# A change to a kernel

A Trainium2 kernel in raw Bass. Each change is traced through the code before it is run; then its result is given, and at the end why.

## The inputs

From the reference program:

~~~python
kernel_name = 'mk_xattn_ffn_d1_seqx_r4_3b9cda'
~~~

The reference program's inputs, by name, type and shape:

~~~text
x: float32 [8, 256, 512]
ctx_2048: float32 [8, 256, 512]
mask_Bx1x2048_fk1: float32 [8, 1, 512]
L0_xattn_Wq: float32 [256, 256]
L0_xattn_bq: float32 [256]
L0_xattn_Wk: float32 [256, 256]
L0_xattn_bk: float32 [256]
L0_xattn_Wv: float32 [256, 256]
L0_xattn_bv: float32 [256]
L0_ffn_router_w: float32 [8, 512]
L0_ffn_shared_gate: float32 [352, 512]
L0_ffn_shared_up: float32 [352, 512]
L0_ffn_shared_down: float32 [512, 352]
L0_ffn_w_gate: float32 [8, 352, 512]
L0_ffn_w_up: float32 [8, 352, 512]
L0_ffn_w_down: float32 [8, 512, 352]
~~~

## The kernel

This version passes the check below. Parts that the changes do not touch are left out, as marked.

~~~python
import concourse.bass as bass
from concourse import mybir
from contextlib import ExitStack
F32 = mybir.dt.float32
BF = mybir.dt.bfloat16
HF = mybir.dt.float16
U32 = mybir.dt.uint32
I32 = mybir.dt.int32
ALU = mybir.AluOpType
ACT = mybir.ActivationFunctionType
AX = mybir.AxisListType
B = 8
T = 512
NU = 16
NG = 32
NE = 8
NTILE = 39
# ... lines 18 to 26 stand in the diff
    def __init__(self):
        self.items = []
    def at(self, when, emit):
        self.items.append((when, len(self.items), emit))
    def run(self, eng):
        for _, _, emit in sorted(self.items, key=lambda x: x[:2]):
            emit(eng)
class Chain:
    def __init__(self, sem):
        self.sem, self.n = sem, 0
    def step(self, eng, ins):
        ins.then_inc(self.sem, 1)
# ... lines 39 to 48 stand in the diff
    stack = ExitStack()
    with stack:
        def sb(name, shape, dt):
            return stack.enter_context(nc.sbuf_tensor(name, shape, dt))
        def sem(name):
            return stack.enter_context(nc.semaphore(name))
        X = sb("X", [128, 16, T], F32)
        ident = sb("ident", [128, 128], F32)
        identb = sb("identb", [128, 128], BF)
        SW = sb("SW", [128, 4384], F32)
        sgw = SW[:, 0:1440].rearrange("p (k i) -> p k i", k=4)
        suw = SW[:, 1440:2848].rearrange("p (k i) -> p k i", k=4)
        sdw = SW[:, 2848:4384].rearrange("p (k i) -> p k i", k=3)
        YB0 = sb("YB0", [128, 8, T], BF)
        BIG = sb("BIG", [128, 8, 4352], BF)
        big = BIG[:, :, :].rearrange("p e n -> p (e n)")
# ... lines 65 to 70 stand in the diff
        E = sb("E", [128, 4, 4, T], F32)
        CT = sb("CT", [128, 2, 2, T], F32)
        XN = sb("XN", [128, 2, 2, T], F32)
        WP = sb("WP", [128, 3072], F32)
        WQ = WP[:, 0:1536].rearrange("p (a b c) -> p a b c", a=3, b=2)
        PT = WP[:, 1536:2560].bitcast(HF).rearrange("p (a b c) -> p a b c", a=2, b=2)
        ML = sb("ML", [128, 2, 4, T], F32)
        MB, U, A = ML[:, 0, 0:2, :], ML[:, 0, 2:4, :], ML[:, 1, 0:2, :]
        RB, T1 = ML[:, 1, 2, :], ML[:, 1, 3, :]
        bvB = sb("bvB", [128, 256], F32)
        bqkc = sb("bqkc", [128, 4], F32)
# ... lines 82 to 90 stand in the diff
        NT = sb("NT", [8, 2, T], HF)
        SM = sb("SM", [128, 32], F32)
        RC = sb("RC", [128, 32], F32)
        ST6 = sb("ST6", [128, 4, 6], F32)
        MV = sb("MV", [128, 4, 2], F32)
        VE = sb("VE", [128, 4], F32)
        R0 = sb("R0", [128, 4], F32)
        RT = sb("RT", [128, 4], F32)
        RR = sb("RR", [128, 2, 4], F32)
        NMR = sb("NMR", [128, 2, 4], F32)
        iotai = sb("iotai", [128, NTILE], I32)
        iotaf = sb("iotaf", [128, NTILE], F32)
        rev8 = sb("rev8", [128, 8], F32)
# ... lines 104 to 106 left out
        PS = stack.enter_context(nc.psum_tensor("PS", [128, 8, T], F32))
        AVB = 7
        ef = E[:, :, :, :].rearrange("p a b c -> p (a b c)")
# ... lines 110 to 114 left out
        Y = [CT[:, :, :, :].rearrange("p a b n -> p (a b) n"), XN[:, :, :, :].rearrange("p a b n -> p (a b) n")]
# ... lines 116 to 120 left out
        at = [2944]
# ... lines 122 to 130 left out
        LG = table([T], rows=8)
# ... lines 132 to 142 left out
        rv = rev8[:, :].rearrange("p (o a) -> p o a", o=1).broadcast_to([128, 4, 8])
        cf = CT[:, :, :, :].rearrange("p a b n -> p (a b n)").bitcast(BF)
        xf = XN[:, :, :, :].rearrange("p a b n -> p (a b n)").bitcast(BF)
        XS = [cf[:, 1024 * i:1024 * i + 1024].rearrange("p (a n) -> p a n", a=2) for i in range(2)]
        XT = [cf[:, 2048 + 1024 * i:3072 + 1024 * i].rearrange("p (k n) -> p k n", k=4) for i in range(2)]
        YS = [xf[:, 1024 * i:1024 * i + 1024].rearrange("p (a n) -> p a n", a=2) for i in range(2)]
        HT = [xf[:, 2048 + 768 * i:2816 + 768 * i].rearrange("p (k n) -> p k n", k=3) for i in range(2)]
        HE = E[:, 2, 0, 0:384].bitcast(BF).rearrange("p (a n) -> p a n", a=2)
        GB = E[:, 0, 0:4, :].rearrange("p a t -> p (a t)").bitcast(BF).rearrange("p (a t) -> p a t", a=8)
        def qb(u):
            return (u % 3 - 1) % 3
        s = {n: sem(n) for n in (
# ... lines 155 to 163 stand in the diff
        s_pw = [sem(f"pw{i}") for i in range(2)]
# ... lines 165 to 170 stand in the diff
        pe, act, dve, pool, sp = (Queue() for _ in range(5))
        dch, pch = Chain(s["dch"]), Chain(s["pch"])
        ring, mring = [], []
        for g in range(NG):
            for st in range(4):
                for jj in range(2):
                    ring.append((g / 2 + (st + .5 * jj) * IT, ("x", g, st, jj)))
                    for a in range(2):
# ... lines 179 to 187 stand in the diff
        yi = {name: i for i, (_, name) in enumerate(mring)}
        when_at = {name: t for t, name in ring + mring}
        NRING, NMX = len(ring), len(mring)
        def slot(name):
            return 3 + 2 * (zi[name] % 2)
        def take_slot(e, name):
            if zi[name] >= 2:
                e.wait_ge(s["rc"], zi[name] - 1)
        def take_bank(e, name):
            if yi[name] >= 3:
                e.wait_ge(s["mc"], yi[name] - 2)
# ... lines 199 to 222 left out
            def f(e):
                if i == 0:
                    e.wait_ge(s["fz"], 1)
                e.dma_start(xs[256 * i:256 * i + 256].rearrange("(a p) t -> p a t", p=128), YB0[:, 0:2, :])\
                    .then_inc(s["fill"], 16)
# ... lines 228 to 230 left out
        def load_tm(e):
            m8 = mask.rearrange("b (c t) -> b c t", t=32)
            for b in range(B):
                e.dma_start(TM[:, b, :], m8[b:b + 1].broadcast_to([8, 16, 32])).then_inc(s["tm"], 16)
        sp.at(0.3, load_tm)
        for b in range(2, B):
            sp.at(2 * b - 6 + .02, load_x(b))
# ... lines 238 to 241 left out
        sp.at(10.02, load_shared)
        sp.at(-20, sp_setup)
        def load_expert(i):
            def emit(e):
                e.dma_start(BIG[:, i, :], we[i]).then_inc(s["we"], 16)
# ... lines 247 to 255 stand in the diff
            e.affine_select(out=identh, in_=identh, compare_op=ALU.not_equal, fill=1.0, base=0,
                            pattern=[[-1, 128]], channel_multiplier=1).then_inc(s["id"], 1)
            e.memset(ident[:, :], 0.0).then_inc(s["id"], 1)
            e.wait_ge(s["id"], 3)
            e.affine_select(out=ident[:, :], in_=ident[:, :], compare_op=ALU.not_equal, fill=1.0, base=0,
                            pattern=[[-1, 128]], channel_multiplier=1).then_inc(s["id"], 1)
            e.memset(identb[:, :], 0.0).then_inc(s["id"], 1)
            e.wait_ge(s["id"], 5)
            e.affine_select(out=identb[:, :], in_=identb[:, :], compare_op=ALU.not_equal, fill=1.0, base=0,
                            pattern=[[-1, 128]], channel_multiplier=1).then_inc(s["id"], 1)
            e.iota(iotai[:, :], [[1, NTILE]], base=0, channel_multiplier=0).then_inc(s["id"], 1)
            e.wait_ge(s["id"], 7)
            e.tensor_copy(iotaf[:, :], iotai[:, :]).then_inc(s["id"], 1)
            e.wait_ge(s["id"], 8)
            e.tensor_scalar(rev8[:, :], iotaf[:, 0:8], -1.0, 8.0, ALU.mult, ALU.add).then_inc(s["id"], 1)
# ... lines 271 to 273 left out
        def aux_store(e):
            e.wait_ge(s["ax"], 1)
            def q_row(r, p, k):
                e.dma_start(auxq[:, r, :].rearrange("b (c t) -> b c t", t=32), ZP[:, p, k, :]).then_inc(s["axw"], 16)
            def k_row(r, p):
                e.dma_start(auxk[:, r, :].rearrange("b (c t) -> b c t", t=32), ZP[:, p, 2, :]).then_inc(s["axw"], 16)
# ... lines 280 to 285 left out
            k_row(3, 0)
            k_row(4, 1)
            e.dma_start(auxk[:, 0:2, :].rearrange("b r t -> b (r t)"), ef[0:8, 0:512].bitcast(HF))\
                .then_inc(s["axw"], 16)
# ... lines 290 to 295 stand in the diff
            e.wait_ge(s["msk"], 16)
            e.tensor_scalar(Z[:, 0, :], MK[:, :], -1.0, 32000.0, ALU.add, ALU.mult)
            e.tensor_scalar(Z[:, 1, :], MK[:, :], 32000.0, None, ALU.mult)
            dch.step(e, e.tensor_scalar(Z[:, 2, :], MK[:, :], -1.0, 32000.0, ALU.add, ALU.mult))
            dch.step(e, e.tensor_copy(ZP[:, 0, :, :], Z[:, :, :]))
            e.tensor_tensor(ZP[:, 1, :, :], Z[:, :, :], ZP[:, 0, :, :], ALU.subtract).then_inc(s["ax"], 1)
        dve.at(-10.8, dve_aux)
        def norm(n, tA, tP, tB, tN):
            k = 2 if n < 8 else 4
            x0 = 2 * n if n < 8 else 4 * (n - 8)
            def stage_a(e):
# ... lines 307 to 314 left out
                for i in range(k):
                    ins = e.bn_aggr(MV[:, i, :], ST6[:, i, :])
# ... lines 317 to 334 left out
            def normalise(e):
# ... lines 336 to 340 left out
                else:
                    if n >= 10:
                        e.wait_ge(s["gu"], tuse[n - 10] + 1)
                        e.wait_ge(s["ba"], n - 9)
                        e.wait_ge(s["yb"], n - 9)
                    elif n == 8:
                        e.wait_ge(s["mp"], yi["v", 15, 1] + 1)
                        e.wait_ge(s["rp"], zi["k", 15, 1] + 1)
                    else:
                        e.wait_ge(s["rp"], zi["q", 15, 1] + 1)
                    dst = Y[n % 2]
                for i in range(k):
                    ins = e.activation(dst[:, i, :], X[:, x0 + i, :], ACT.Identity,
                                       bias=NMR[:, n % 2, i:i + 1], scale=RR[:, n % 2, i:i + 1])
                ins.then_inc(s["xn"], 1)
            dve.at(tA, stage_a)
            pool.at(tP, stage_p)
# ... lines 358 to 363 stand in the diff
                name = ("qk"[i], w, h)
                cols = slice(256 * h, 256 * h + 256)
                def mm(e):
                    take_slot(e, name)
                    if h == 0:
                        if i == 0:
                            e.wait_ge(s["xn"], b + 1)
                        else:
                            e.wait_ge(s_ct[b % 2], 16 * (b // 2 + 1))
                        if w == 0:
                            e.wait_ge(s["w1"], 16) if i else e.wait_ge(s["w"], 32)
                    for kt in range(2):
                        src = XN[:, b % 2, kt, cols] if i == 0 else CT[:, b % 2, kt, cols]
                        ins = e.matmul(PS[:, slot(name), 0:256], WQ[:, i, kt, 128 * o:128 * o + 128], src,
                                       start=(kt == 0), stop=(kt == 1))
# ... lines 379 to 456 stand in the diff
                e.wait_ge(s_pw[0], 48 * (w + 1))
# ... lines 458 to 475 stand in the diff
                name = ("v", w, j)
                st = 2 * half + j
                bank = yi[name] % 3
                def mm(e):
                    take_bank(e, name)
                    if j == 0:
                        e.wait_ge(s_ct[b % 2], 16 * (b // 2 + 1))
                        if w == 0:
                            e.wait_ge(s["w2"], 16)
                    for kt in range(2):
                        ins = e.matmul(PS[:, bank, 0:256], CT[:, b % 2, kt, 128 * st:128 * st + 128],
                                       WQ[:, 2, kt, :], start=(kt == 0), stop=(kt == 1))
                    ins.then_inc(s["mp"], 1)
# ... lines 489 to 498 left out
                def scale(e):
# ... lines 500 to 506 left out
        def load_ctx(b):
            def emit(e):
                e.wait_ge(s["mp"], yi["v", 2 * b - 3, 1] + 1)
                e.wait_ge(s["rp"], zi["k", 2 * b - 3, 1] + 1)
# ... lines 511 to 514 left out
            sp.at(when_at["v", 2 * b - 3, 1] + .4 * IT, emit)
        def scores_max(g):
            u, j0 = g // 2, 2 * (g % 2)
            for tt in range(4):
                for jj in range(2):
                    for a in range(2):
                        name = ("s", g, tt, jj, a)
# ... lines 522 to 528 stand in the diff
                        def mx(e, tt=tt, jj=jj, a=a, name=name):
                            e.wait_ge(s["mp"], yi[name] + 1)
                            c = 4 * tt + 2 * a + jj
                            e.tensor_reduce(MX[:, g % 2, c:c + 1], PS[:, yi[name] % 3, :], AX.X, ALU.max)\
                                .then_inc(s["mc"], 1)
                        pe.at(when_at[name], mm)
                        dve.at(when_at[name] + DA, mx)
            last = ("s", g, 3, 1, 1)
            def split(e):
                e.wait_ge(s["mc"], yi[last] + 1)
                if g >= 2:
                    e.wait_ge(s["rp"], zi["n", g - 2] + 1)
                top = MX[:, g % 2, :].rearrange("p (t a j) -> p t a j", t=4, a=2)
                p = NMP[:, g % 2, :, :].rearrange("p t (a q j) -> p t a q j", a=2, q=2)
                dch.step(e, e.tensor_scalar(p[:, :, :, 0, :], top, -1 / 32768, None, ALU.mult))
                e.scalar_tensor_tensor(p[:, :, :, 1, :], top, -1 / 32768, p[:, :, :, 0, :], ALU.mult, ALU.subtract)\
                    .then_inc(s["nm"], 1)
# ... lines 546 to 548 left out
            def turn(e):
                take_slot(e, name)
                e.wait_ge(s["nm"], g + 1)
                if g == 0:
                    e.wait_ge(s["id"], 2)
                for tt in range(4):
                    ins = e.transpose(turned[:, 128 * tt:128 * tt + 128], NMP[:, g % 2, tt, :], identh)
                ins.then_inc(s["rp"], 1)
            pe.at(when_at[name], turn)
            def evac(e):
                e.wait_ge(s["rp"], zi[name] + 1)
                if g >= 2:
                    e.wait_ge(s_nl[g % 2], 32 * (g // 2))
                e.activation(NT[:, g % 2, :], turned[:, 0:T], ACT.Copy).then_inc(s["rc"], 1)
# ... lines 563 to 569 stand in the diff
            sp.at(when_at[name] + .3 * IT, place)
        def attend(g):
            u, j0, b = g // 2, 2 * (g % 2), g // 4
            t0 = g / 2
            for st in range(4):
                for jj in range(2):
                    name = ("x", g, st, jj)
                    def mm(e, st=st, jj=jj, name=name):
                        if st == 0 and jj == 0:
                            e.wait_ge(s_nl[g % 2], 32 * (g // 2 + 1))
                        take_slot(e, name)
                        for a in range(2):
                            rows = slice(64 * a, 64 * a + NK)
                            ins = e.matmul(PS[:, slot(name) + a, :],
                                           QK[rows, qb(u), 1, j0 + jj, 128 * st:128 * st + 128],
                                           QK[rows, qb(u), 0, j0 + jj, :], start=True, stop=True)
                        ins.then_inc(s["rp"], 1)
                    pe.at(when_at[name], mm)
                    def ex(e, st=st, jj=jj, name=name):
# ... lines 589 to 594 left out
                        e.activation(E[:, st, 2 * jj:2 * jj + 2, :], PS[:, slot(name):slot(name) + 2, :], ACT.Exp,
                                     scale=1 / 1024).then_inc(s["rc"], 1)
                    act.at(when_at[name] + DA, ex)
                def av(e, st=st):
                    e.wait_ge(s["rc"], zi["x", g, st, 1] + 1)
# ... lines 600 to 606 left out
                    for hh in range(4):
                        ins = e.matmul(PS[32 * hh:32 * hh + 32, AVB, :],
                                       VT[:, b % 2, st, 4 * (g % 4) + hh, :], E[:, st, hh, :],
                                       start=(st == 0), stop=(st == 3))
                    ins.then_inc(s["av"], 1)
                pe.at(t0 + (st + 1.25) * IT, av)
# ... lines 613 to 641 stand in the diff
                if u:
                    e.wait_ge(s["rw"], 16 * u)
                if u == 0:
                    e.wait_ge(s["tm"], 16 * B)
                dch.step(e, e.reciprocal(RC[:, :], SM[:, :]))
                e.tensor_tensor(RC[:, :], RC[:, :], TM[:, b, :], ALU.mult).then_inc(s["rr"], 1)
            dve.at(t0 + 14.9 / 32, recip)
            def spread(e):
# ... lines 650 to 652 left out
                if u:
                    e.wait_ge(s["a"], u)
                e.dma_start(RB[:, :], recs[u].rearrange("(h o c) t -> h o (c t)", o=1, c=16)
                            .broadcast_to([8, 16, T])).then_inc(s["rb"], 16)
# ... lines 657 to 668 stand in the diff
            norm(b, 2 * b - 5 + .70, 2 * b - 5 + .75, 2 * b - 4 + .31, 2 * b - 4 + .40)
# ... lines 670 to 676 stand in the diff
            load_ctx(b)
        for g in range(NG):
            scores_max(g)
            attend(g)
        for u in range(NU):
            finish_unit(u)
        seq = [("T", 0, 0), ("T", 0, 1), ("T", 1, 0), ("G", 0, 2), ("T", 1, 1), ("G", 0, 0), ("T", 2, 0), ("R", 0),
               ("G", 1, 2), ("T", 2, 1), ("T", 3, 0), ("R", 1), ("T", 3, 1), ("G", 2, 2), ("R", 2), ("G", 3, 2), ("R", 3),
# ... lines 685 to 712 left out
        def turn_block(blk, j):
            item = ("T", blk, j)
            pair = 2 * (gi[item] % 2)
            def mm(e):
                if blk == 0 and j == 0:
                    e.wait_ge(s["mc"], NMX)
                    e.wait_ge(s["rc"], NRING)
                    e.wait_ge(s["ave"], NG)
                wait_pair(e, item)
                e.wait_ge(s["xn"], 8 + blk + 1)
                for k in (2 * j, 2 * j + 1):
                    for nt in range(4):
                        ins = e.transpose(PS[:, pair + k % 2, 128 * nt:128 * nt + 128],
                                          Y[blk % 2][:, nt, 128 * k:128 * k + 128], ident[:, :])
                ins.then_inc(s["gu"], 1)
# ... lines 728 to 734 left out
        def shared_gate_up(blk, it):
# ... lines 736 to 738 left out
            def mm(c, k):
                def f(e):
                    if c == 0 and k == 0:
                        wait_pair(e, item)
                        e.wait_ge(s["te"], 2 * (blk + 1))
                        if blk == 0:
                            e.wait_ge(s["sw"], 48)
                    wide = w + 8 if it == 2 and c == 0 else w
                    ins = e.matmul(PS[0:wide, pair + c, :], (sgw, suw)[c][:, k, 128 * it:128 * it + wide],
                                   yT[blk][:, k, :], start=(k == 0), stop=(k == 3))
                    if c == 1 and k == 3:
                        ins.then_inc(s["gu"], 1)
                return f
# ... lines 752 to 796 left out
            def mm(e):
                e.wait_ge(s["lg"], blk + 1)
                if r >= 4:
                    e.wait_ge(s["de"], r - 3)
                for nt in range(4):
                    ins = e.transpose(PS[:, bank, 8 * nt:8 * nt + 8], LG[:, 128 * nt:128 * nt + 128],
                                      ident[0:8, 0:8])
                ins.then_inc(s["dn"], 1)
# ... lines 805 to 809 left out
                e.tensor_copy(LT, PS[:, bank, 0:32].rearrange("p (a b) -> p a b", a=4)).then_inc(s["de"], 1)
                e.wait_ge(s["de"], r + 1)
                dch.step(e, e.tensor_reduce(LM, LT, AX.X, ALU.max))
                e.tensor_tensor(LE, LT, bc(LM), ALU.subtract).then_inc(s["le"], 1)
# ... lines 814 to 832 left out
        def route():
            item = ("C",)
            r = dq[item]
            bank = 4 + r % 4
# ... lines 837 to 839 left out
            def mm(e):
                e.wait_ge(s["M"], 1)
                e.wait_ge(s["tr"], 4)
                if r >= 4:
                    e.wait_ge(s["de"], r - 3)
                m = MM.rearrange("p a b -> p (a b)")
                e.matmul(PS[:, bank, 0:128], tri, m, start=True, stop=True)
                e.matmul(PS[:, bank, 128:256], ones, m, start=True, stop=True).then_inc(s["dn"], 1)
            pe.at(when(item), mm)
            def slots(e):
# ... lines 850 to 853 left out
                e.tensor_copy(TT, PS[:, bank, 128:256].rearrange("p (a b) -> p a b", a=16)).then_inc(s["de"], 1)
                e.wait_ge(s["de"], r + 1)
                def running(src, a, b, n):
                    d = 1
                    while d < n:
# ... lines 859 to 861 left out
                        src = dst
# ... lines 863 to 902 left out
        def shared_down(blk, nt):
            item = ("D", blk, nt)
            r = dq[item]
            bank = 4 + r % 4
            def mm(e):
# ... lines 908 to 917 left out
                for it in range(3):
                    h = HS2[0:96, H2[blk], n] if it == 2 else \
                        HS[:, blk, it, n] if blk < 2 else E[:, 1, 2 * (blk - 2) + it, n]
                    ins = e.matmul(PS[:, bank, :], h, sdw[0:IW[it], it, :], start=(it == 0), stop=(it == 2))
# ... lines 922 to 927 left out
                e.scalar_tensor_tensor(acc, PS[:, bank, :], 0.5, acc, ALU.mult, ALU.add).then_inc(s["de"], 1)
            dve.at(when(item) + .7 * dt_, evac)
        def add_base(blk):
            def f(e):
                e.wait_ge(s["xn"], 8 + blk + 1)
                for nt in range(4):
                    ins = e.tensor_tensor(X[:, 4 * blk + nt, :], X[:, 4 * blk + nt, :], Y[blk % 2][:, nt, :], ALU.add)
                ins.then_inc(s["ba"], 1)
            return f
        def narrow(blk):
            def f(e):
                e.wait_ge(s["xn"], 8 + blk + 1)
                if blk == 0:
                    e.wait_ge(s["fill"], 16 * NP)
                if blk == 2:
                    e.wait_ge(s["pt0"], NU)
# ... lines 944 to 951 stand in the diff
            if q[0] == "T":
                turn_block(q[1], q[2])
            elif q[0] == "G":
                shared_gate_up(q[1], q[2])
# ... lines 956 to 963 left out
        norm(10, 14.80, 14.85, 15.10, when(("T", 0, 1)) + .6 * dt_)
        t0 = when(("G", 0, 0))
        norm(11, t0 + .8 * dt_, t0 + .85 * dt_, t0 + .9 * dt_, when(("G", 1, 2)) + .56 * dt_)
        act.at(when(("T", 0, 1)) + .55 * dt_, narrow(0))
        act.at(when(("T", 1, 1)) + .55 * dt_, narrow(1))
# ... lines 969 to 971 left out
        pool.at(15.2, add_base(1))
        pool.at(t0 + .9 * dt_, add_base(2))
        pool.at(t0 + .95 * dt_, add_base(3))
        def early_expert(i):
# ... lines 976 to 981 stand in the diff
            return f
        for i in range(7):
            pool.at(15.3 if i == 0 else 16.95 + i / 1000 if i < 4 else t0 + (.86 + i / 1000) * dt_, early_expert(i))
        expert, regs = {}, []
        def load_slots(j):
            def f(e):
                if j == 0:
                    e.wait_ge(s["sc"], 16 * 32)
                    e.wait_ge(s["ba"], 3)
                    e.wait_ge(s["yb"], 3)
                    e.wait_ge(s["gu"], tuse[2] + 1)
                if j >= 2:
                    e.wait_ge(s["xt"], j - 1)
                e.dma_start(XS[j % 2], xs[256 * j:256 * j + 256].rearrange("(a p) t -> p a t", p=128))\
                    .then_inc(s_xs[j % 2], 16)
            sp.at(tb + j - 1.5, f)
        def turn_slots(j):
            bank = PS[:, 6, :].bitcast(BF)
            def mm(e):
                e.wait_ge(s_xs[j % 2], 16 * (j // 2 + 1))
                if j == 0:
                    e.wait_ge(s["de"], ndq)
                    e.wait_ge(s["id"], 6)
                else:
                    e.wait_ge(s["xte"], j)
                for k in range(4):
                    for a in range(2):
                        ins = e.transpose(bank[:, 256 * k + 128 * a:256 * k + 128 * a + 128],
                                          XS[j % 2][:, a, 128 * k:128 * k + 128], identb[:, :])
                ins.then_inc(s["xt"], 1)
# ... lines 1012 to 1018 left out
        def gate_up(j, a):
            q = 2 * j + a
            def mm(e):
# ... lines 1022 to 1035 left out
                for c in range(2):
                    for k in range(4):
                        ins = e.matmul(PS[:, 2 * a + c, 0:352], XT[j % 2][:, k, 128 * a:128 * a + 128],
# ... lines 1039 to 1060 left out
        def turn_hidden(j, a):
            q = 2 * j + a
            bank = PS[:, 7, :].bitcast(BF)[:, 0:768].rearrange("p (k a n) -> p k a n", k=3, a=2)
            def mm(e):
                if q == 0:
                    e.wait_ge(s["hp"], 1)
                    e.wait_ge(s["de"], ndq)
                else:
                    e.wait_ge(s["hte"], q)
                e.wait_ge(s["h2"], q + 1)
                for k in range(3):
                    ins = e.transpose(bank[:, k, a, :], HE[:, a, 128 * k:128 * k + 128], identb[:, :])
                ins.then_inc(s["ht"], 1)
# ... lines 1074 to 1085 left out
        def down(j, a):
            r = 2 * j + a
            def mm(e):
                e.wait_ge(s["hte"], r + 1)
                if r >= 2:
                    e.wait_ge(s["de2"], r - 1)
                for it in range(3):
                    ins = e.matmul(PS[:, 4 + a, :], HT[j % 2][:, it, 128 * a:128 * a + 128],
                                   big[:, bass.ds(expert[r] + (2816 + 512 * it), 512)],
                                   start=(it == 0), stop=(it == 2))
                ins.then_inc(s["d2"], 1)
# ... lines 1097 to 1120 left out
        te = tb + NP + 3.0
        def gather(i, c):
            n = 2 * i + c
            def f(e):
                if n == 0:
                    e.wait_ge(s_ys[0], 8 * NP)
                    e.wait_ge(s_ys[1], 8 * NP)
                    e.wait_ge(s["h"], len(hq))
                if n >= 8:
                    e.wait_ge(s["ga"], n - 7)
                e.indirect_dma_start(GB[:, n % 8, :], None, ys,
                                     bass.IndirectOffsetOnAxis(ap=SL[:, c, i:i + 1], axis=0)).then_inc(s_g[n % 8], 16)
# ... lines 1133 to 1203 left out
~~~

## The check

Each version is built for the chip and then run in the instruction-level simulator with its race detector on. The run must end, and the outputs must be finite and agree with the reference within bounds. A version can fail by a data race, a semaphore race, a deadlock, NaN or inf, wrong values, a read of memory that it has not written, or a refusal by the build. The simulator fills memory that was never written with NaN and refuses most reads of bytes that still belong to an earlier tile.

## Change 1, to the kernel above

~~~diff
--- before.py
+++ after.py
@@ -18,9 +18,9 @@
 NP = 20
 NPRE = 3
 NX = 53
-NK = 55
 QP = (0, 1, 0)
 KP = (0, 0, 1)
+NK = 55
 IT = 1 / 8
 IW = (128, 128, 96)
 class Queue:
@@ -39,10 +39,10 @@
         self.n += 1
         eng.wait_ge(self.sem, self.n)
 def xattn_moe(nc, x, ctx, mask, maskc, wqkv, bqk, bv, sg, su, sd, we, out):
-    prt = nc.dram_tensor("scr_parts", (NU, 2, 8, 48, T), HF, kind="Internal").ap()
+    prt = nc.dram_tensor("scr_parts", (NU, 2, 8, NK, T), HF, kind="Internal").ap()
     auxq = nc.dram_tensor("scr_auxq", (B, 5, T), HF, kind="Internal").ap()
     auxk = nc.dram_tensor("scr_auxk", (B, 7, T), HF, kind="Internal").ap()
-    sums = nc.dram_tensor("scr_sums", (NU, 8, T), F32, kind="Internal").ap()
+    usc = nc.dram_tensor("scr_u", (NU, 2, 128, T), F32, kind="Internal").ap()
     recs = nc.dram_tensor("scr_recs", (NU, 128, 32), F32, kind="Internal").ap()
     xs = nc.dram_tensor("scr_xs", (256 * NP, T), BF, kind="Internal").ap()
     ys = nc.dram_tensor("scr_ys", (128 * NTILE, T), BF, kind="Internal").ap()
@@ -65,6 +65,8 @@
         QK = big[:, 0:12288].bitcast(HF).rearrange("p (a b c d) -> p a b c d", a=3, b=2, c=4)
         identh = big[:, 12288:12416].bitcast(HF)
         SQ = big[:, 13312:15360].bitcast(F32).rearrange("p (a t) -> p a t", a=2)
+        SQW = big[:, 15360:17408].bitcast(F32).rearrange("p (i k c) -> p i k c", i=2, k=2)
+        OO = big[:, 17408:17664].bitcast(F32)
         late = big[:, 24576:34816].bitcast(F32)
         VT = late[:, 0:4096].rearrange("p (a b c d) -> p a b c d", a=2, b=4, c=16)
         FB = late[:, 4096:5120].rearrange("p (a t) -> p a t", a=2)
@@ -82,9 +84,10 @@
         smc = sb("smc", [128, 32], F32)
         TM = sb("TM", [128, B, 32], F32)
         zero = sb("zero", [128, 1], F32)
-        PK = sb("PK", [128, 2], F32)
-        RO = sb("RO", [128, 2], F32)
-        PW = sb("PW", [128, 3], F32)
+        few = big[:, 17664:17792].bitcast(F32)
+        SQA = few[:, 0:4].rearrange("p (a k) -> p a k", a=2)
+        NQK, BB, PW, IQ, KN = few[:, 4:8], few[:, 8:12], few[:, 12:16], few[:, 16:18], few[:, 18:20]
+        COL = few[:, 20:36].rearrange("p (a k) -> p a k", a=2)
         mhalf = sb("mhalf", [128, 4], F32)
         MX = sb("MX", [128, 2, 16], F32)
         NMP = sb("NMP", [128, 2, 4, 8], HF)
@@ -155,9 +158,9 @@
             "we", "fill", "fz", "tr", "M", "rt", "sc", "yb", "xt", "xte", "g2", "th2", "h2", "d2", "de2", "ga", "hp", "ht", "hte",
             "w1", "w2", "tm", "fr0", "fr1", "pt0", "pt1",
             "w", "sw", "msk", "ax", "axw", "id", "vt1", "cst", "nm", "av",
-            "rp", "rc", "mp", "mc", "pk", "ro",
+            "rp", "rc", "mp", "mc", "oo", "sw2", "sqa", "bal0", "knd", "krd", "krr", "bal", "axp0", "ua",
             "ave", "vs", "sr", "rr", "rw", "rb", "a", "lnA", "lnP", "lnB", "xn",
-            "dch", "pch", "gu", "te", "th", "h", "lg", "dn", "de", "ba", "y", "le", "rx", "out", "c1")}
+            "dch", "pch", "gu", "te", "th", "h", "lg", "dn", "de", "ba", "y", "le", "rx", "out")}
         s_x = [sem(f"x{i}") for i in range(B)]
         s_ct = [sem(f"ct{i}") for i in range(2)]
         s_mb = [sem(f"mb{i}") for i in range(2)]
@@ -165,6 +168,7 @@
         s_ld = [sem(f"ld{i}") for i in range(3)]
         s_nl = [sem(f"nl{i}") for i in range(2)]
         s_u = [sem(f"u{i}") for i in range(2)]
+        s_ap = [sem(f"axp{i}") for i in "eo"]
         s_ys = [sem(f"ys{i}") for i in range(2)]
         s_xs = [sem(f"xs{i}") for i in range(2)]
         s_g = [sem(f"gth{i}") for i in range(8)]
@@ -179,9 +183,12 @@
                         mring.append((g / 2 - 1 + (st + .1 + .5 * jj + .01 * a) * IT, ("s", g, st, jj, a)))
             ring.append((g / 2 - 1 + 5.75 * IT, ("n", g)))
         for w in range(NU):
-            ring += [(w - 3 + 2.75 * IT, ("q", w, 0)), (w - 3 + 3.75 * IT, ("q", w, 1)),
-                     (w - 3 + 4.75 * IT, ("k", w, 0)), (w - 3 + 6.75 * IT, ("k", w, 1))]
-            mring += [(w - 2 + .75 * IT, ("v", w, 0)), (w - 2 + 7.75 * IT, ("v", w, 1))]
+            ring += [(w - 3 + 3.75 * IT, ("q", w, 0)), (w - 3 + 4.75 * IT, ("q", w, 1)),
+                     (w - 3 + 6.75 * IT, ("k", w, 0)), (w - 3 + 7.75 * IT, ("k", w, 1))]
+            mring += [(w - 2 + .75 * IT, ("v", w, 0)), (w - 2 + 2.75 * IT, ("v", w, 1))]
+        mring.append((-3 + 3.6 * IT, ("w",)))
+        for b in range(B):
+            mring.append((2 * b - 3 + 3.7 * IT if b == 0 else 2 * b - 4 + 5.8 * IT, ("f", b)))
         ring.sort()
         mring.sort()
         zi = {name: i for i, (_, name) in enumerate(ring)}
@@ -247,9 +254,9 @@
             return emit
         def pool_setup(e):
             e.memset(mhalf[:, :], -0.5)
-            e.memset(PW[:, 0:1], -0.25)
-            e.memset(PW[:, 1:2], 0.25)
-            e.memset(PW[:, 2:3], -1.0)
+            e.memset(PW[:, 0:2], -0.25)
+            e.memset(PW[:, 2:4], 0.25)
+            e.memset(OO, 1.0).then_inc(s["oo"], 1)
             e.memset(zero[:, :], 0.0)
             e.memset(identh, 0.0).then_inc(s["id"], 1)
             e.wait_ge(s["id"], 1)
@@ -290,6 +297,19 @@
             e.dma_start(auxk[:, 5:7, :].rearrange("b r t -> b (r t)"), ef[0:8, 512:1024].bitcast(HF))\
                 .then_inc(s["axw"], 16)
         pool.at(-12.5, aux_store)
+        def aux_place(b):
+            def f(e):
+                if b < 2:
+                    e.wait_ge(s["axw"], 10 * 16)
+                for i in range(2):
+                    n = 7 if i else 5
+                    src = (auxq, auxk)[i][b].rearrange("(o r) t -> o r t", o=1).broadcast_to([8, n, T])
+                    for o in range(2):
+                        e.dma_start(prt[2 * b + o, i, :, 48:48 + n, :], src).then_inc(s_ap[b % 2] if b else s["axp0"], 16)
+            return f
+        pool.at(-12.4, aux_place(0))
+        for b in range(1, B):
+            sp.at(-1 + .1 if b == 1 else 2 * b - 4 + .1, aux_place(b))
         def dve_aux(e):
             e.memset(ef[0:8, 0:512].bitcast(HF), 32000.0)
             e.memset(ef[0:8, 512:1024].bitcast(HF), 32768.0)
@@ -358,6 +378,85 @@
             dve.at(tB, stage_b)
             act.at(tN, normalise)
         DA = .2 * IT
+        def weight_norms():
+            name = ("w",)
+            bank = yi[name] % 3
+            def squares(e):
+                e.wait_ge(s["w"], 32)
+                e.activation(SQW[:, 0, :, :], WQ[:, 0, :, :], ACT.Square)
+                e.wait_ge(s["w1"], 16)
+                e.activation(SQW[:, 1, :, :], WQ[:, 1, :, :], ACT.Square).then_inc(s["sw2"], 1)
+            act.at(-15, squares)
+            def mm(e):
+                e.wait_ge(s["sw2"], 1)
+                e.wait_ge(s["oo"], 1)
+                for i in range(2):
+                    for o in range(2):
+                        for kt in range(2):
+                            ins = e.matmul(PS[:, bank, 2 * i + o:2 * i + o + 1], SQW[:, i, kt, 128 * o:128 * o + 128],
+                                           OO[:, 0:1], start=(kt == 0), stop=(kt == 1))
+                ins.then_inc(s["mp"], 1)
+            pe.at(when_at[name], mm)
+            def fetch(e):
+                e.wait_ge(s["mp"], yi[name] + 1)
+                dch.step(e, e.tensor_copy(NQK, PS[:, bank, 0:4]))
+                e.tensor_tensor(BB, bqkc[:, :], bqkc[:, :], ALU.mult)
+                e.tensor_scalar(NQK[:, 0:2], NQK[:, 0:2], 131072.0, None, ALU.mult).then_inc(s["mc"], 1)
+            dve.at(when_at[name] + DA, fetch)
+            def base_q(e):
+                e.wait_ge(s["mc"], yi[name] + 1)
+                pch.step(e, e.tensor_scalar(BB, BB, 512.0, None, ALU.mult))
+                pch.step(e, e.tensor_tensor(IQ, NQK[:, 0:2], BB[:, 0:2], ALU.add))
+                pch.step(e, e.tensor_scalar(IQ, IQ, 1e-30, None, ALU.max))
+                pch.step(e, e.tensor_tensor(IQ, IQ, PW[:, 0:2], ALU.pow))
+                pch.step(e, e.tensor_scalar(IQ, IQ, 8.0, None, ALU.mult))
+            pool.at(when_at[name] + .3 * IT, base_q)
+        def balance(b):
+            name = ("f", b)
+            bank = yi[name] % 3
+            r8, bq, sk, bk = (COL[:, b % 2, 2 * i:2 * i + 2] for i in range(4))
+            def squares(e):
+                e.wait_ge(s_ct[b % 2], 16 * (b // 2 + 1))
+                if b >= 2:
+                    e.wait_ge(s["mp"], yi["f", b - 2] + 1)
+                for kt in range(2):
+                    ins = e.activation(SQ[:, kt, :], CT[:, b % 2, kt, :], ACT.Square,
+                                       accum_out=SQA[:, b % 2, kt:kt + 1])
+                ins.then_inc(s["sqa"], 1)
+            act.at(-14 if b == 0 else when_at[name] - 1.2 * IT, squares)
+            def mm(e):
+                take_bank(e, name)
+                e.wait_ge(s["sqa"], b + 1)
+                for kt in range(2):
+                    ins = e.matmul(PS[:, bank, 0:1], OO, SQA[:, b % 2, kt:kt + 1], start=(kt == 0), stop=(kt == 1))
+                ins.then_inc(s["mp"], 1)
+            pe.at(when_at[name], mm)
+            def fetch(e):
+                e.wait_ge(s["mp"], yi[name] + 1)
+                if b:
+                    e.wait_ge(s["krd"], b)
+                e.tensor_tensor(KN, NQK[:, 2:4], PS[:, bank, 0:1].broadcast_to([128, 2]), ALU.mult)\
+                    .then_inc(s["mc"], 1)
+            dve.at(when_at[name] + DA, fetch)
+            def ratio(e):
+                e.wait_ge(s["mc"], yi[name] + 1)
+                if b >= 2:
+                    e.wait_ge(s["rc"], zi["k", 2 * b - 3, 1] + 1)
+                pch.step(e, e.tensor_tensor(KN, KN, BB[:, 2:4], ALU.add))
+                pch.step(e, e.tensor_scalar(KN, KN, 1e-30, None, ALU.max))
+                pch.step(e, e.tensor_tensor(KN, KN, PW[:, 2:4], ALU.pow))
+                e.tensor_tensor(r8, KN, IQ, ALU.mult).then_inc(s["krd"], 1)
+            pool.at(when_at[name] + .31 * IT, ratio)
+            def invert(e):
+                e.wait_ge(s["krd"], b + 1)
+                e.reciprocal(sk, r8).then_inc(s["krr"], 1)
+            dve.at(when_at[name] + .6 * IT, invert)
+            def columns(e):
+                e.wait_ge(s["krr"], b + 1)
+                e.tensor_tensor(bq, bqkc[:, 0:2], r8, ALU.mult)
+                pch.step(e, e.tensor_scalar(sk, sk, 256.0, None, ALU.mult))
+                e.tensor_tensor(bk, bqkc[:, 2:4], sk, ALU.mult).then_inc(s["bal"], 1)
+            pool.at(when_at[name] + .32 * IT, columns)
         def project_qk(w, i):
             b, o = w // 2, w % 2
             def half(h):
@@ -379,78 +478,42 @@
                     ins.then_inc(s["rp"], 1)
                 pe.at(when_at[name], mm)
                 def evac(e):
-                    if w == 0 and i == 0 and h == 0:
-                        e.wait_ge(s["w"], 32)
-                        e.activation(bqkc[:, 0:2], bqkc[:, 0:2], ACT.Copy, scale=8.0).then_inc(s["c1"], 1)
-                        e.activation(bqkc[:, 2:4], bqkc[:, 2:4], ACT.Copy, scale=32.0).then_inc(s["c1"], 1)
-                        e.wait_ge(s["c1"], 2)
                     e.wait_ge(s["rp"], zi[name] + 1)
+                    e.wait_ge(s["bal"], b + 1)
                     if w and h == 0:
                         e.wait_ge(s["fr%d" % i], w)
                     e.activation(FB[:, i, cols], PS[:, slot(name), 0:256], ACT.Identity,
-                                 bias=bqkc[:, 2 * i + o:2 * i + o + 1], scale=32.0 if i else 8.0).then_inc(s["rc"], 1)
+                                 bias=COL[:, b % 2, 4 * i + 2 + o:4 * i + 3 + o],
+                                 scale=COL[:, b % 2, 4 * i + o:4 * i + o + 1]).then_inc(s["rc"], 1)
                 act.at(when_at[name] + DA, evac)
             half(0)
             half(1)
-        def split_unit(w):
+        def split_part(w, i):
             b = w // 2
-            key = when_at["k", w, 1]
+            name = ("qk"[i], w, 1)
+            chain = pch if w or i else dch
+            t1 = T1[:, :] if w or i else ef[:, 7168:7680]
+            fr, pt = s["fr%d" % i], s["pt%d" % i]
             z = zero[:, 0:1].broadcast_to([128, T])
-            def peak(e):
-                e.wait_ge(s["rc"], zi["k", w, 1] + 1)
+            def split(e):
+                e.wait_ge(s["rc"], zi[name] + 1)
+                e.wait_ge(s_mb[b % 2], 16 * (b // 2 + 1))
+                if w == 0:
+                    e.wait_ge(s["id"], 1)
                 if w:
-                    e.wait_ge(s["ro"], w)
-                else:
-                    e.wait_ge(s["id"], 1)
-                if w == 0:
-                    dch.step(e, e.tensor_tensor(SQ[:, :, :], FB[:, :, :], FB[:, :, :], ALU.mult))
-                    e.tensor_reduce(PK[:, :], SQ[:, :, :], AX.X, ALU.add).then_inc(s["pk"], 1)
-                    return
-                pch.step(e, e.tensor_tensor(SQ[:, :, :], FB[:, :, :], FB[:, :, :], ALU.mult))
-                n = T // 2
-                while n > 1:
-                    pch.step(e, e.tensor_tensor(SQ[:, :, 0:n], SQ[:, :, 0:n], SQ[:, :, n:2 * n], ALU.add))
-                    n //= 2
-                e.tensor_tensor(PK[:, :], SQ[:, :, 0], SQ[:, :, 1], ALU.add).then_inc(s["pk"], 1)
-            (pool if w else dve).at(key + .4 * IT, peak)
-            def balance(e):
-                e.wait_ge(s["pk"], w + 1)
-                if w:
-                    e.wait_ge(s["fr0"], w)
-                    e.wait_ge(s["fr1"], w)
-                pch.step(e, e.tensor_scalar(PK[:, :], PK[:, :], 1e-30, None, ALU.max))
-                pch.step(e, e.tensor_tensor(PK[:, :], PK[:, :], PW[:, 0:2], ALU.pow))
-                pch.step(e, e.tensor_tensor(RO[:, 0:1], PK[:, 0:1], PK[:, 1:2], ALU.mult))
-                pch.step(e, e.tensor_tensor(PK[:, 0:1], RO[:, 0:1], PW[:, 2:3], ALU.pow))
-                pch.step(e, e.tensor_tensor(PK[:, 1:2], RO[:, 0:1], PK[:, 0:1], ALU.mult))
-                pch.step(e, e.tensor_scalar(PK[:, 1:2], PK[:, 1:2], -1.0, 2.0, ALU.mult, ALU.add))
-                e.tensor_tensor(RO[:, 1:2], PK[:, 0:1], PK[:, 1:2], ALU.mult).then_inc(s["ro"], 1)
-            pool.at(key + .41 * IT, balance)
-            def split(i):
-                chain = pch if w or i else dch
-                t1 = T1[:, :] if w or i else ef[:, 7168:7680]
-                fr, pt = s["fr%d" % i], s["pt%d" % i]
-                def f(e):
-                    e.wait_ge(s["ro"], w + 1)
-                    e.wait_ge(s_mb[b % 2], 16 * (b // 2 + 1))
-                    if w:
-                        e.wait_ge(pt, w)
-                        e.wait_ge(s_pw[i], 48 * w)
-                        e.wait_ge(s["pt%d" % (1 - i)], w + i)
-                    e.tensor_tensor(t1, FB[:, i, :], RO[:, i:i + 1].broadcast_to([128, T]), ALU.mult).then_inc(fr, 1)
-                    e.wait_ge(fr, w + 1)
-                    chain.step(e, e.tensor_tensor(t1, t1, MB[:, b % 2, :], ALU.mult))
-                    chain.step(e, e.tensor_tensor(PT[:, i, 0, :], t1, z, ALU.add))
-                    e.tensor_tensor(PT[:, i, 1, :], t1, PT[:, i, 0, :], ALU.subtract).then_inc(pt, 1)
-                (pool if w or i else dve).at(key + (.42 + .01 * i) * IT, f)
-                def write(e):
-                    e.wait_ge(pt, w + 1)
-                    for m in range(3):
-                        e.dma_start(prt[w, i, :, 16 * m:16 * m + 16, :], PT[:, i, (QP, KP)[i][m], :])\
-                            .then_inc(s_pw[i], 16)
-                sp.at(key + (3.2 + 1.4 * i) * IT, write)
-            split(0)
-            split(1)
+                    e.wait_ge(pt, w)
+                    e.wait_ge(s_pw[i], 48 * w)
+                    e.wait_ge(s["pt%d" % (1 - i)], w + i)
+                e.tensor_tensor(t1, FB[:, i, :], MB[:, b % 2, :], ALU.mult).then_inc(fr, 1)
+                e.wait_ge(fr, w + 1)
+                chain.step(e, e.tensor_tensor(PT[:, i, 0, :], t1, z, ALU.add))
+                e.tensor_tensor(PT[:, i, 1, :], t1, PT[:, i, 0, :], ALU.subtract).then_inc(pt, 1)
+            (pool if w or i else dve).at(when_at[name] + .4 * IT, split)
+            def write(e):
+                e.wait_ge(pt, w + 1)
+                for m in range(3):
+                    e.dma_start(prt[w, i, :, 16 * m:16 * m + 16, :], PT[:, i, (QP, KP)[i][m], :]).then_inc(s_pw[i], 16)
+            sp.at(when_at[name] + 1.7 * IT, write)
         def load_unit(w):
             b = w // 2
             def emit(e):
@@ -458,18 +521,13 @@
                 e.wait_ge(s_pw[1], 48 * (w + 1))
                 if w >= 3:
                     e.wait_ge(s["rp"], zi["x", 2 * w - 5, 3, 1] + 1)
-                if w == 0:
-                    e.wait_ge(s["axw"], 10 * 16)
-                done = s_ld[w % 3]
+                e.wait_ge(s_ap[b % 2], 64 * ((b + 1) // 2)) if b else e.wait_ge(s["axp0"], 64)
                 for i in range(2):
-                    src = prt[w, i].rearrange("(j a) m t -> a m j t", a=2)
-                    aux = (auxq, auxk)[i][b].rearrange("r (o t) -> r o t", o=1)
-                    n = 7 if i else 5
+                    src = prt[w, i].rearrange("(j a) r t -> a r j t", a=2)
+                    n = NK if i else NX
                     for a in range(2):
-                        e.dma_start(QK[64 * a:64 * a + 48, qb(w), i, :, :], src[a]).then_inc(done, 16)
-                        e.dma_start(QK[64 * a + 48:64 * a + 48 + n, qb(w), i, :, :], aux.broadcast_to([n, 4, T]))\
-                            .then_inc(done, 16)
-            sp.at(w - 2 + 4.7 * IT, emit)
+                        e.dma_start(QK[64 * a:64 * a + n, qb(w), i, :, :], src[a, 0:n]).then_inc(s_ld[w % 3], 16)
+            sp.at(w - 2 + 2.9 * IT, emit)
         def project_v(w):
             b, half = w // 2, w % 2
             def part(j):
@@ -522,7 +580,7 @@
                         def mm(e, tt=tt, jj=jj, a=a, name=name):
                             take_bank(e, name)
                             if g % 2 == 0 and tt == jj == a == 0:
-                                e.wait_ge(s_ld[u % 3], 8 * 16 * (u // 3 + 1))
+                                e.wait_ge(s_ld[u % 3], 4 * 16 * (u // 3 + 1))
                             rows = slice(64 * a, 64 * a + NX)
                             e.matmul(PS[:, yi[name] % 3, :], QK[rows, qb(u), 0, j0 + jj, 128 * tt:128 * tt + 128],
                                      QK[rows, qb(u), 1, j0 + jj, :], start=True, stop=True).then_inc(s["mp"], 1)
@@ -563,7 +621,7 @@
             act.at(when_at[name] + DA, evac)
             def place(e):
                 e.wait_ge(s["rc"], zi[name] + 1)
-                e.wait_ge(s_ld[u % 3], 8 * 16 * (u // 3 + 1))
+                e.wait_ge(s_ld[u % 3], 4 * 16 * (u // 3 + 1))
                 for a in range(2):
                     e.dma_start(QK[64 * a + NX:64 * a + NK, qb(u), 0, j0:j0 + 2, :], NT[4 * a:4 * a + 4, g % 2, :])\
                         .then_inc(s_nl[g % 2], 16)
@@ -613,29 +671,28 @@
             def evac(e):
                 e.wait_ge(s["av"], 4 * g + 4)
                 if g >= 2:
-                    e.wait_ge(s_u[g % 2], 80 * (g // 2))
+                    e.wait_ge(s_u[g % 2], 16 * (g // 2))
                 e.activation(U[:, g % 2, :], PS[:, AVB, :], ACT.Copy).then_inc(s["ave"], 1)
             act.at(t0 + 4.6 * IT, evac)
             def move(e):
                 e.wait_ge(s["ave"], g + 1)
-                if g % 2 == 0 and u >= 2:
-                    e.wait_ge(s["a"], u - 1)
-                if u == 0 and g == 0:
-                    e.wait_ge(s["ax"], 1)
-                for hh in range(4):
-                    m = 64 * (g % 2) + 16 * hh
-                    e.dma_start(A[m:m + 16, u % 2, :], U[32 * hh:32 * hh + 16, g % 2, :]).then_inc(s_u[g % 2], 16)
-                e.dma_start(sums[u, 2 * j0:2 * j0 + 4], U[16:128:32, g % 2, :]).then_inc(s_u[g % 2], 16)
+                e.dma_start(usc[u, g % 2], U[:, g % 2, :]).then_inc(s_u[g % 2], 16)
             sp.at(t0 + 5.2 * IT, move)
         def finish_unit(u):
             b, o = u // 2, u % 2
             t0 = u + 1 + 6 / 32
             def read(e):
-                e.wait_ge(s_u[0], 80 * (u + 1))
-                e.wait_ge(s_u[1], 80 * (u + 1))
+                e.wait_ge(s_u[0], 16 * (u + 1))
+                e.wait_ge(s_u[1], 16 * (u + 1))
                 if u:
                     e.wait_ge(s["rr"], u)
-                e.dma_start(SM[:, :], sums[u].rearrange("h (c t) -> (h c) t", t=32)).then_inc(s["sr"], 16)
+                src = usc[u].rearrange("g (h d) t -> (g h) d t", d=32)
+                e.dma_start(SM[:, :], src[:, 16, :].rearrange("h (c t) -> h c t", t=32)).then_inc(s["sr"], 16)
+                if u == 0:
+                    e.wait_ge(s["ax"], 1)
+                if u >= 2:
+                    e.wait_ge(s["a"], u - 1)
+                e.dma_start(A[:, u % 2, :], src[:, 0:16, :]).then_inc(s["ua"], 16)
             sp.at(t0 + 5 / 32, read)
             def recip(e):
                 e.wait_ge(s["sr"], 16 * (u + 1))
@@ -657,12 +714,14 @@
             sp.at(t0 + 17.5 / 32, spread)
             def add(e):
                 e.wait_ge(s["rb"], 16 * (u + 1))
-                e.wait_ge(s_u[0], 80 * (u + 1))
-                e.wait_ge(s_u[1], 80 * (u + 1))
+                e.wait_ge(s["ua"], 16 * (u + 1))
                 e.wait_ge(s["xn"], b + 1)
                 pch.step(e, e.tensor_tensor(RB[:, :], A[:, u % 2, :], RB[:, :], ALU.mult))
                 e.tensor_tensor(X[:, u, :], X[:, u, :], RB[:, :], ALU.add).then_inc(s["a"], 1)
             pool.at(t0 + 24 / 32, add)
+        weight_norms()
+        for b in range(B):
+            balance(b)
         norm(0, -12, -13, -11, -11)
         norm(1, -1.5, -1.45, -1.4, -1.35)
         for b in range(2, B):
@@ -670,7 +729,8 @@
         for w in range(NU):
             project_qk(w, 0)
             project_qk(w, 1)
-            split_unit(w)
+            split_part(w, 0)
+            split_part(w, 1)
             project_v(w)
             load_unit(w)
         for b in range(2, B):
@@ -944,8 +1004,8 @@
                     e.wait_ge(s["pt1"], NU)
                 if blk == 3:
                     e.wait_ge(s["ave"], NG)
-                    e.wait_ge(s_u[0], 80 * NU)
-                    e.wait_ge(s_u[1], 80 * NU)
+                    e.wait_ge(s_u[0], 16 * NU)
+                    e.wait_ge(s_u[1], 16 * NU)
                 e.activation(YBF[blk], Y[blk % 2], ACT.Copy).then_inc(s["yb"], 1)
             return f
         for q in seq + last:
@@ -976,6 +1036,8 @@
             def f(e):
                 if i <= 2:
                     e.wait_ge(s["rp"], zi["x", 31 if i else 29, 3, 1] + 1)
+                if i == 3:
+                    e.wait_ge(s["rc"], zi["k", 15, 1] + 1)
                 if i >= 5:
                     e.wait_ge(s["av"], 4 * NG)
                 load_expert(i)(e)
~~~

### Trace

**Step 1. The hunks in order.**
- `NK` moves above first use. `prt` rows go from 48 to NK=55. `sums` gives way to `usc` (NU,2,128,T).
- New views in `big`: `SQW`, `OO`, `few` (holding SQA, NQK, BB, PW, IQ, KN, COL). PK and RO go.
- Semaphores: `pk`, `ro`, `c1` go; `oo`, `sw2`, `sqa`, `krd`, `krr`, `bal`, `axp0`, `ua`, `s_ap` and others come.
- Ring times for q, k, v move; `("w",)` and `("f", b)` join `mring`.
- `aux_place` writes rows 48 and up of `prt`.
- `weight_norms` and `balance` compute the scales into COL; evac uses COL; `split_unit` becomes `split_part`.
- `load_unit` issues 4 DMAs instead of 8, with matching `s_ld` waits.
- `move` is one DMA (`s_u` 16); `read` loads SM and A, the latter on `ua`.
- `narrow` counts change, and `early_expert(3)` waits on `rc`.

**Step 2. Do the new views fit?** `SQW` is 2048 bf16 = 1024 fp32 = 2·2·256. `OO` is 128 fp32. `few` has 64 fp32 and COL ends at 36. Ranges 13312–15360, 15360–17408, 17408–17664 and 17664–17792 are disjoint. Expert 3 covers 13056–17408 and expert 4 starts at 17408. `early_expert(3)` waits for `zi["k",15,1]+1`, the last COL reader, whose evac waited `bal` 8. Expert 4 comes later on the same Pool queue. This closes against the printed views; lines 110–130 are left out.

**Step 3. Balance arithmetic.** IQ = 8·Nq^-0.25 and KN = Nk^0.25, so r8 = 8r and sk = 256/r8 = 32/r. The product of scales stays 256, as with the removed 8 and 32. `bqkc` is no longer scaled in place, and bq and bk multiply it by r8 and sk. The scores keep their value.

**Step 4. Balance ordering.** yi of w is 0 (time -2.55), f0 is 1 (-2.5375), and q(0,0) sits at -2.531. DVE fetches at -2.525 and -2.5125. Pool runs base_q at -2.5125, ratio at -2.499, columns at -2.4975; DVE invert is at -2.4625. Could columns block what invert needs? It waits `krr`, raised by invert, which needs only `krd` from ratio, earlier on Pool. No cycle. For b=2, f is at .725, ratio waits evac of k(1,1) at about -1.006, and q(4,0) is at 1.469. For b=7, f is at 10.725 and q(14,0) at 11.469. KN reuse is closed by `e.wait_ge(s["krd"], b)`; SQA reuse by the `mp` wait on f(b-2).

**Step 5. Can `load_ctx` overwrite CT while ACT squares it?** It waits `mp` for v(2b-3,1), later in PE order than f(b-2), and that matmul waited `sqa`. The Trainium skill's TensorE page says matmuls complete in program order, so this closes.

**Step 6. PSUM.** The four weight groups in one bank run start then stop one after another; a later start clears bits, not finished data, as the PSUM page has it. `fetch` has one PSUM input, and bank reuse goes through `take_bank`.

**Step 7. `prt` and QK.** q takes rows 0:53 = 48+5, k takes 0:55 = 48+7. `axp0` reaches 4·16 = 64. Odd b on `s_ap[1]`: 64, 128, 192, 256; even b≥2 on `s_ap[0]`: 64, 128, 192; `64*((b+1)//2)` agrees. Can b=3's increments meet b=1's wait? `load_unit(2)` and `(3)` wait on SP at .36 and 1.36, before `aux_place(3)` at 2.1 on that queue. Ordered. The dropped `axw` wait survives through `aux_place(0)`, which waits 160 before raising `axp0`. `s_ld` gets 4·16 per unit, as waited.

**Step 8. Splits.** `fr` guards FB, `pt` and `s_pw` guard PT, and the opposite `pt` guards T1. For w=1, i=0 the waits are pt0≥1, s_pw[0]≥48, pt1≥1. SP writes at w-2.19 and w-1.82 precede `load_unit` at w-1.64. No cycle appears.

**Step 9. `usc` shapes.** `(g h)` merges, since 4·32·T = 128·T. Row 16 of each 32 is the sum and rows 0:16 are data; head 4g+hh lands at partition 16(4g+hh), as before. The U copy was already 128 rows. `s_u` per parity: evac(g) waits 16·(g//2) before the next move, and read(u) waits 16(u+1) on SP at u+1.34, before the next moves at u+1.65 and u+2.15. Ordered.

**Step 10. Is one `ua` semaphore enough for A?** `read(u)` issues `e.dma_start(A[:, u % 2, :], ...).then_inc(s["ua"], 16)`; `add(u)` on Pool waits `e.wait_ge(s["ua"], 16 * (u + 1))`. For u=0 the wait is for 16. SP issues A(0) in read(0) at 1.34 and A(1) in read(1) at 2.34. What holds A(1) back? Its waits are `s_u` 32 and 32 and `rr` ≥ 1; `a` is waited only for u≥2. `rr` 1 comes from recip(0), which needs `sr` 16, the SM load, not the A load. spread(0), between them on SP, cannot name `ua` in its left-out lines, since the name is new. So nothing orders A(1) behind A(0)'s arrival or behind add(0)'s wait. Increments from A(1) may count toward the 16.

**Step 11. Later trips.** Middle, u=5: read(6) waits `a` ≥ 5, meaning adds 0..4; add(5), waiting for 96, may still be pending while A(6) is in flight. Last pair, u=14: read(15) waits `a` ≥ 14, again one short of add(14). The two slots of A share one semaphore. The DMA page says completion is not FIFO per issuing engine and warns of exactly this sharing, asking for one semaphore per in-flight slot. By contrast `sr` is protected by `rr` ≥ u before the next SM load, `rb` by `a` ≥ u in spread, and `s_u`, `s_nl`, `s_xs` are split by parity. No such line exists for `ua`.

**Step 12. Weighing.** The remaining areas close on printed lines. The `ua` fault is structural: for every u from 0 to 14, the wait can be met by two different DMAs' increments. It is first met at units 0 and 1, and a race detector that orders increments against waits should report it whatever the numbers turn out to be. So the semaphore race ranks first. The forecast is a failure by semaphore race on `ua`.

Verdict before the run: it fails with a semaphore race (chance of passing: 12 in 100).

### Result

The version failed with a semaphore race.

~~~text
SemaphoreRace: SP (I-742) increments semaphore 149:ua from 208 to 224 and is not ordered after Pool (I-12420)'s wait for it >= 208, which can be met by SP (I-711) (incremented it to 208) and also by this update: on hardware the wait may pass after either.
~~~

## Trying a fix

Steps 10 and 11 found this fault. The Pool wait for 208 is `add(12)`; the SP increment from 208 to 224 is the A load of `read(13)`, whose `a` wait asks only for 12. Each of A's two slots needs its own semaphore.

~~~diff
--- before.py
+++ after.py
@@ -159,5 +159,5 @@
             "w1", "w2", "tm", "fr0", "fr1", "pt0", "pt1",
             "w", "sw", "msk", "ax", "axw", "id", "vt1", "cst", "nm", "av",
-            "rp", "rc", "mp", "mc", "oo", "sw2", "sqa", "bal0", "knd", "krd", "krr", "bal", "axp0", "ua",
+            "rp", "rc", "mp", "mc", "oo", "sw2", "sqa", "bal0", "knd", "krd", "krr", "bal", "axp0",
             "ave", "vs", "sr", "rr", "rw", "rb", "a", "lnA", "lnP", "lnB", "xn",
             "dch", "pch", "gu", "te", "th", "h", "lg", "dn", "de", "ba", "y", "le", "rx", "out")}
@@ -170,4 +170,5 @@
         s_u = [sem(f"u{i}") for i in range(2)]
         s_ap = [sem(f"axp{i}") for i in "eo"]
+        s_ua = [sem(f"ua{i}") for i in range(2)]
         s_ys = [sem(f"ys{i}") for i in range(2)]
         s_xs = [sem(f"xs{i}") for i in range(2)]
@@ -693,5 +694,5 @@
                 if u >= 2:
                     e.wait_ge(s["a"], u - 1)
-                e.dma_start(A[:, u % 2, :], src[:, 0:16, :]).then_inc(s["ua"], 16)
+                e.dma_start(A[:, u % 2, :], src[:, 0:16, :]).then_inc(s_ua[u % 2], 16)
             sp.at(t0 + 5 / 32, read)
             def recip(e):
@@ -715,5 +716,5 @@
             def add(e):
                 e.wait_ge(s["rb"], 16 * (u + 1))
-                e.wait_ge(s["ua"], 16 * (u + 1))
+                e.wait_ge(s_ua[u % 2], 16 * (u // 2 + 1))
                 e.wait_ge(s["xn"], b + 1)
                 pch.step(e, e.tensor_tensor(RB[:, :], A[:, u % 2, :], RB[:, :], ALU.mult))
~~~

The load after unit u on the same semaphore is unit u+2's. `read(u+2)` waits `a` ≥ u+1, raised by `add(u)` after its own wait, so no uncounted increment can meet that wait. Each semaphore gets 8 loads, and the counts run from 16 to 128. One semaphore more is needed in total. No wait grows stricter, so no new cycle arises. The main risk is a second fault in the many rearranged orders that this report hid. Chance of passing: 83 in 100.

The patched version passed the check.

The run bears out the shared count; the patched version was not run on a chip. The patch cures the fault and keeps both slots of A and the single-DMA loads. "Each of A's two slots needs its own semaphore" is too strong: making `read(u)` wait `a` ≥ u before the A load would also order it. "No wait grows stricter" is false: `add(u)` can no longer pass on the other slot's increments. No other printed place needs mending.

## Why change 1 failed

The DMA page gives the rule: two DMAs in flight on one semaphore can fill each other's count. Before the change A was filled by the moves counted on `s_u`. The next move of a parity waited `ave`, whose `evac` had first waited for all earlier increments of that semaphore, so each came after those that `add` counted.

The trace in hindsight. The forecast was right; step 10 found the shared `ua`. Its "nothing orders A(1)" is false. Pool runs `add(u)` at u+1.9375 and the k split of w=u+4 at u+2.019; SP's `write` waits for that split's `pt` at u+2.181, before `read(u+1)` at u+2.344. The last w is 15, so this fence covers u=0 to 11 and u=12 is the first open one. Step 11's "add(5), waiting for 96, may still be pending" is therefore false, as are step 12's "for every u from 0 to 14" and "first met at units 0 and 1". Units 13 and 14 are not settled by the message. Step 1's "`NK` moves above first use" is false too: the line moves down past `QP` and `KP`, and it stood above its first use before. Step 10 ruled on the left-out lines of `spread` from the newness of the name, which does not exclude another ordering wait. The patched version's pass settles the simulator's view of steps 2 to 9.

To carry over. When the loads into a two-slot buffer share one semaphore, check that each load's increments are ordered after the previous load's consumer wait, or after the increments which that wait counts, and trace the last units separately, where waits from a pipeline's earlier stages run out.
